# A change to a kernel

A Trainium2 kernel in raw Bass. Each change is traced through the code before it is run; then its result is given, and at the end why.

## The inputs

From the reference program:

~~~python
kernel_name = 'mk_prb_d2_jaxref_r8_d898b8'
~~~

The reference program's inputs, by name, type and shape:

~~~text
L0_attn_x: float32 [4, 512, 256]
L0_attn_w_q: float32 [256, 256]
L0_attn_w_k: float32 [256, 64]
L0_attn_w_v: float32 [256, 64]
L0_attn_w_o: float32 [256, 256]
L0_attn_attn_norm_w: float32 [256]
L0_attn_moe_norm_w: float32 [256]
L0_attn_gate_w: float32 [256, 8]
L0_attn_w1: float32 [8, 256, 128]
L0_attn_w3: float32 [8, 256, 128]
L0_attn_w2: float32 [8, 128, 256]
L0_ffn_W1: float32 [7, 256, 256]
L0_ffn_Wg: float32 [7, 256, 256]
L0_ffn_W2: float32 [7, 256, 256]
L0_ffn_Ws1: float32 [256, 256]
L0_ffn_Wsg: float32 [256, 256]
L0_ffn_Ws2: float32 [256, 256]
L0_ffn_gate_w: float32 [256, 7]
L0_ffn_gate_b: float32 [7]
L0_ffn_biases: float32 [7]
L1_attn_w_qkv: float32 [768, 256]
L1_attn_w_proj: float32 [256, 256]
L1_attn_b_proj: float32 [256]
L1_ffn_W_fc: float32 [1024, 256]
L1_ffn_W_proj: float32 [256, 1024]
~~~

## The kernel

This version passes the check below. Parts that the changes do not touch are left out, as marked.

~~~python
import concourse.bass as bass
from concourse import mybir
from contextlib import ExitStack
F32 = mybir.dt.float32
FR = mybir.dt.float32r
BF16 = mybir.dt.bfloat16
ALU = mybir.AluOpType
ACT = mybir.ActivationFunctionType
AX = mybir.AxisListType
P = 128
B, L, D = 4, 512, 256
NT = L // P
T = B * NT
DK = D // P
HQ, HKV, HD = 16, 4, 16
REP = HQ // HKV
QK = (HQ + HKV) * HD
QKV = QK + HKV * HD
EPS = 1e-5
BIG = -1e30
NE = 8
GW = 8 * (2 * B - 1)
HF, HM = 256, 128
H2, D2 = 8, 32
HID = 1024
HB = HID // P
GROUP = 64
NG = HID * D // P // GROUP
FEPS = 2.0 ** -23
TERN_EDGE = 257 / 512
PARTS = 6
ROWS = PARTS * HD
AUG = ROWS + HD
U0 = 4 * P
class Ring:
    def __init__(self, depth, uses):
        self.depth, self.total = depth, len(uses)
        self.index, self.by, self.count = {}, [], {"act": 0, "dve": 0}
        for r, (name, who) in enumerate(uses):
            self.index[name] = r
            self.count[who] += 1
            self.by.append((who, self.count[who]))
        assert self.total % depth == 0
    def written(self, b, name):
        return self.total * b + self.index[name] + 1
    def full(self, b, name):
        return self.total * (b + 1) + self.index[name] + 1
SHARE = (4, 2, 1, 1)
P1 = [(g, t, range(j, j + SHARE[t])) for g in range(HKV) for t in range(NT) for j in range(0, REP, SHARE[t])]
P2 = [(g, kb, range(j, j + SHARE[3 - kb])) for g in range(HKV) for kb in range(NT)
      for j in range(0, REP, SHARE[3 - kb])]
P2_LAST = [max(n for n, (g, kb, _) in enumerate(P2) if NT * g + kb == s) for s in range(HQ)]
QT_DVE, MT_DVE = (1, 3, 5), (1, 3, 5, 7)
AV_LAG = 2
RING1 = Ring(3, [(("qkv", t), "act") for t in range(NT)]
             + [(("kt", g), "dve") for g in range(HKV)]
             + [(("qt", i), "dve" if i in QT_DVE else "act") for i in range(HQ // 2)]
             + [(("p1", n), "dve") for n in range(len(P1))]
             + [(("mt", i), "dve" if i in MT_DVE else "act") for i in range(HQ // 2)]
             + [(("p2", n), "act") for n in range(len(P2))]
             + [(("ot", t), "dve") for t in range(NT)]
             + [(("ao", k), "dve") for k in range(DK)]
             + [(("wo", t), "dve") for t in range(NT // 2)])
LAYER2 = ([("kv", t) for t in range(NT)] + [("h", 0), ("q", 0), ("q", 1), ("hi", 0), ("h", 1), ("lo", 0), ("vk", 0)]
          + [("h", 2), ("hi", 1), ("y", 0), ("lo", 1)] + [("o1", t) for t in range(NT)]
          + [("hi", 2), ("h", 3), ("lo", 2), ("y", 1), ("ot", 0), ("ot", 1)]
          + [("hi", 3), ("h", 4), ("lo", 3), ("y", 2), ("hi", 4), ("h", 5), ("lo", 4), ("y", 3)]
          + [("hi", 5), ("h", 6), ("lo", 5), ("y", 4), ("hi", 6), ("h", 7), ("lo", 6), ("y", 5)]
          + [("hi", 7), ("pr", 0), ("pr", 1), ("lo", 7), ("y", 6), ("pr", 2), ("pr", 3), ("y", 7), ("sum", 0), ("fin", 0)])
RING2 = Ring(5, [(s, "act" if s[0] in ("kv", "q") else "dve") for s in LAYER2
                 if s[0] in ("kv", "q", "vk", "h", "o1", "ot", "pr")])
KEEP = 3
SLOTS = 50
PLACES = dict(start=1, qkv=1, rope=4, split0=5, split1=2, qt=(2, 5, 7), p1=(1, 3, 5, 7, 9), p0=1, negm=2, mt=(2, 4), p2=(), av=1, ot=1,
              ao=2, wo=1)
def layer1_body():
    slot = [0]
    body = []
    def experts(n):
        for _ in range(n):
            if slot[0] < SLOTS:
                body.append(("x", slot[0]))
                slot[0] += 1
    experts(PLACES["start"])
    body += [("qkv", t) for t in range(NT)]
    experts(PLACES["qkv"])
    body.append(("rope", 0))
    experts(PLACES["rope"])
    body.append(("split", 0))
    experts(PLACES["split0"])
    body.append(("split", 1))
    body.append(("w", 1))
    experts(PLACES["split1"])
    for g in range(HKV):
        body.append(("kt", g))
    for i in range(HQ // 2):
        body.append(("qt", i))
        if i in PLACES["qt"]:
            experts(1)
    experts(PLACES["p0"])
    for n in range(len(P1)):
        body.append(("p1", n))
        if n % 11 in PLACES["p1"]:
            experts(1)
    body.append(("negm", 0))
    body.append(("w", 2))
    experts(PLACES["negm"])
    for i in range(HQ // 2):
        body.append(("mt", i))
        if i in PLACES["mt"]:
            experts(1)
    for n in range(len(P2)):
        body.append(("p2", n))
        if n in PLACES["p2"]:
            experts(1)
        if n in P2_LAST[AV_LAG:]:
            body.append(("av", P2_LAST.index(n) - AV_LAG))
    experts(PLACES["av"])
    body += [("av", s) for s in range(HQ - AV_LAG, HQ)]
    experts(PLACES["ot"])
    for t in range(NT):
        body.append(("ot", t))
    experts(PLACES["ao"])
    body += [("ao", k) for k in range(DK)]
    experts(PLACES["wo"])
    body += [("wo", t) for t in range(NT // 2)]
    experts(SLOTS)
    body += [("norm", 0)]
    return body
BODY1 = layer1_body()
def build(nc, x, cs, mask, ident, tri, w_qkv, w_o, anw, mnw, gate_f, gate_m, gate_b, bias_f,
          w_ffn, w_moe, w_qkv2, b_proj2, w_tern, out):
    ctx, att, first, late, raws, exp, acts = (ExitStack() for _ in range(7))
    def mem(name, shape, dt=F32, where=ctx):
        return where.enter_context(nc.sbuf_tensor(name, shape, dt))
    def sem(name):
        return ctx.enter_context(nc.semaphore(name))
    with ctx:
        acc = mem("acc", [P, T, D])
        xn = mem("xn", [P, T, D])
        xTh = mem("xTh", [P, DK, B * L], FR)
        xTl = mem("xTl", [P, DK, B * L], FR)
        idf = mem("idf", [P, P])
        idb = mem("idb", [P, P], BF16)
        tri_s = mem("tri_s", [P, 8, 8])
        mnw_s = mem("mnw_s", [P, DK])
        halves = mem("halves", [P, T])
        st6 = mem("st6", [P, T, 6])
        mv = mem("mv", [P, T, 2])
        var_e = mem("var_e", [P, T])
        rstd = mem("rstd", [P, T])
        r1 = mem("r1", [P, T])
        small = mem("small", [P, T])
        small2 = mem("small2", [P, T])
        comb = [mem(f"comb{i}", [P, T, NE]) for i in range(2)]
        gh = [mem(f"gh{i}", [P, DK, GW], FR) for i in range(2)]
        gl = [mem(f"gl{i}", [P, DK, GW], FR) for i in range(2)]
        graw = mem("graw", [P, 2, DK, GW])
# ... lines 159 to 195 left out
        PT = [v.rearrange("p (j q) -> p j q", j=REP) for v in
# ... lines 197 to 244 left out
        PS = [ctx.enter_context(nc.psum_tensor(f"PS{i}", [P, 512], F32)) for i in range(8)]
        OACC = PS[3]
        YB, SUMS = PS[5:7], PS[7]
# ... lines 248 to 264 left out
        XS = [{n: sem(f"expert_{n}_{i}") for n in ("raw_in", "split", "g_full", "u_full", "silu", "t_done",
# ... lines 266 to 272 left out
        w2_hi, pool_body1, pool_body3, dve_body3 = map(sem, ["w2_hi", "pool_body1", "pool_body3", "dve_body3"])
        for s in XS:
            s["scaled"] = sem("scaled_" + ("f", "m")[XS.index(s)])
        held = [sem("held_act"), sem("held_pool")]
        y_full, y_out, stored, yout_free, acts_set = map(sem, ["y_full", "y_out", "stored", "yout_free", "acts_set"])
        lgT = [c[0:8 * B, 0:L] for c in (gcmp[1], gcmq[1][:, :])]
        block = ctx.enter_context(nc.Block())
        def flat(t):
            return t[:, :, :].rearrange("p k c -> p (k c)")
        tb2, traw2 = (v[:, :, :, :].rearrange("p a g c -> p (a g) c") for v in (tb, traw))
        tabs2, tsc2, tth2 = (v[:, :, :].rearrange("p a g -> p (a g)") for v in (tabs, tscb, tth))
        def rope_views(i):
            def pairs(v):
                return v.rearrange("p t (h c two) -> p t h c two", c=HD // 2, two=2)
            src, dst = pairs(qkv[:, :, :]), pairs(rq[:, :, :])
            shape = [P, NT, HQ + HKV, HD // 2]
            cos, sin = (cs_s[:, c, :, :].rearrange("p t (o c) -> p t o c", o=1).to_broadcast(shape) for c in (0, 1))
            tmp = rt[i][:, :, :].rearrange("p t (h c) -> p t h c", c=HD // 2)
            return src[:, :, :, :, 0], src[:, :, :, :, 1], cos, sin, dst[:, :, :, :, i], tmp
        O_CREDIT = 4
        class Chain:
            def __init__(self, eng, semaphore, base=0):
                self.eng, self.sem, self.base, self.n = eng, semaphore, base, 0
            def __call__(self, instruction):
                instruction.then_inc(self.sem, 1)
                self.n += 1
                self.eng.wait_ge(self.sem, self.base + self.n)
        def hold(eng, counted):
            eng.sem_inc(counted, 1)
        def ring_done(ring, i, b, r):
            who, n = ring.by[r]
            return a_free[i][who], ring.count[who] * b + n + ring.count[who]
        def wait_full(eng, ring, i, b, name):
            eng.wait_ge(a_full[i], ring.full(b, name))
            return PS[ring.index[name] % ring.depth]
        def wait_done(eng, ring, i, b, name):
            eng.wait_ge(*ring_done(ring, i, b, ring.index[name]))
        def take_bank(eng, ring, i, b, name):
            r = ring.index[name]
            if r >= ring.depth:
                eng.wait_ge(*ring_done(ring, i, b, r - ring.depth))
            else:
                who, n = ring.by[ring.total - ring.depth + r]
                eng.wait_ge(a_free[i][who], ring.count[who] * b + n)
            return PS[r % ring.depth]
        def emptied(ins, ring, i, name):
            who, _ = ring.by[ring.index[name]]
            ins.then_inc(a_free[i][who], 1)
        def three(eng, psum, pairs, first=True, last=True):
            n = 0
            for (ah, al, bh, bl) in pairs:
                for lhs, rhs in ((ah, bh), (ah, bl), (al, bh)):
                    ins = eng.matmul(psum, lhs, rhs, start=first and n == 0, stop=last and n == 3 * len(pairs) - 1)
                    n += 1
            return ins
        BANKS = [dict(g=[PS[4]], u=[PS[5]], o=[[PS[6], PS[7]]]),
                 dict(g=[PS[0], PS[1]], u=[PS[2], PS[3]], o=[[PS[4], PS[5]], [PS[6], PS[7]]])]
        BLOCKS = [HF // P, HM // P]
        HALVES = [8 * BLOCKS[0], 8 * BLOCKS[1]]
        def w_view(i, q, which):
            W = (Wh, Wl)[which][q]
            if i == 0:
                v = W[:, :].rearrange("p (m k c) -> p m k c", m=3, k=2)
                return v[:, 0], v[:, 1], v[:, 2]
            v = W[:, 0:4 * HM].rearrange("p (k m c) -> p m k c", m=2, k=2)
            return v[:, 0], v[:, 1], W[:, 4 * HM:4 * HM + D].rearrange("p (k c) -> p k c", k=1)
        def pe_up(eng, i, b, n, m, gate):
            s, q, c = XS[i], n // 4, n % 4
            h = BLOCKS[i] * n + m
            banks = BANKS[i]["g" if gate else "u"]
            if gate and m == 0 and c == 0:
                eng.wait_ge(s["split"], 2 * b + q + 1)
            eng.wait_ge(s["silu" if gate else "t_done"], HALVES[i] * b + h + 1)
            bank = banks[h % len(banks)]
            j = 0 if gate else 1
            wh, wl = w_view(i, q % 2, 0)[j], w_view(i, q % 2, 1)[j]
            cols = slice(m * P, m * P + P)
            tok = slice(c * L, c * L + L)
            ins = three(eng, bank[:, :], [(wh[:, k, cols], wl[:, k, cols], xTh[:, k, tok], xTl[:, k, tok])
                                          for k in range(DK)])
            ins.then_inc(s["g_full" if gate else "u_full"], 1)
        def pe_down(eng, i, b, n, part):
            s, q = XS[i], n // 4
            eng.wait_ge(s["lo_done"], HALVES[i] * b + BLOCKS[i] * (n + 1) + 2)
            eng.wait_ge(s["acc_done"], 16 * b + 2 * n + part + 1)
            if part == 0:
                eng.wait_ge(log_out, i + 1)
            bank = BANKS[i]["o"][n % len(BANKS[i]["o"])][part]
            wh, wl = w_view(i, q, 0)[2], w_view(i, q, 1)[2]
            for ti in range(2):
# ... lines 363 to 367 left out
        def act_silu(eng, i, b, h):
            s = XS[i]
            eng.wait_ge(s["g_full"], HALVES[i] * b + h + 1)
            eng.wait_ge(s["lo_done"], HALVES[i] * b + h + 1)
            g = BANKS[i]["g"]
            eng.activation(hid_t[h % 2][:, :], g[h % len(g)][:, :], ACT.Silu).then_inc(s["silu"], 1)
        def act_hi(eng, i, b, h):
            s, n, m = XS[i], h // BLOCKS[i], h % BLOCKS[i]
            eng.wait_ge(s["t_done"], HALVES[i] * b + h + 1 + len(BANKS[i]["u"]))
            eng.wait_ge(s["o_full"], 16 * b + 2 * n - 2 + O_CREDIT)
            eng.activation(hid_h[n % 2][m][:, :], hid_t[h % 2][:, :], ACT.Copy).then_inc(s["hi_done"], 1)
        def dve_product(eng, i, b, h):
            s = XS[i]
            eng.wait_ge(s["u_full"], HALVES[i] * b + h + 1)
            eng.wait_ge(s["silu"], HALVES[i] * b + h + 1 + len(BANKS[i]["g"]))
            u = BANKS[i]["u"]
            eng.tensor_tensor(hid_t[h % 2][:, :], hid_t[h % 2][:, :], u[h % len(u)][:, :], ALU.mult)\
               .then_inc(s["t_done"], 1)
        def pool_lo(eng, i, b, h):
            s, n, m = XS[i], h // BLOCKS[i], h % BLOCKS[i]
            eng.wait_ge(s["hi_done"], HALVES[i] * b + h + 1)
            eng.tensor_tensor(hid_l[n % 2][m][:, :], hid_t[h % 2][:, :], hid_h[n % 2][m][:, :].bitcast(F32),
                              ALU.subtract).then_inc(s["lo_done"], 1)
        def dve_add(eng, i, b, n, part):
            s, q, c = XS[i], n // 4, n % 4
            eng.wait_ge(s["o_full"], 16 * b + 2 * n + part + 1 + O_CREDIT)
            eng.wait_ge(s["acc_done"], 16 * b + 2 * n + part + 1)
            bank = BANKS[i]["o"][n % len(BANKS[i]["o"])][part]
            for ti in range(2):
                t = NT * c + 2 * part + ti
                w = comb[i][:, t, 2 * b + q:2 * b + q + 1] if isinstance(b, int) else \
                    comb[i][:, t, bass.ds(2 * b + q, 1)]
                ins = eng.scalar_tensor_tensor(out=acc[:, t, :], in0=bank[:, ti * D:(ti + 1) * D], scalar=w,
                                               in1=acc[:, t, :], op0=ALU.mult, op1=ALU.add)
            ins.then_inc(s["acc_done"], 1)
        def expert_step(i, k, who, eng, b, last=False):
# ... lines 404 to 414 left out
            else:
                todo = {0: [("g", n, 0), ("silu", 2 * n)],
                        1: [("u", n, 0), ("product", 2 * n)],
                        2: [("down", n - 1, 0), ("hi", 2 * n)],
                        3: [("g", n, 1), ("silu", 2 * n + 1), ("lo", 2 * n), ("add", n - 1, 0)],
                        4: [("u", n, 1), ("product", 2 * n + 1)],
                        5: [("down", n - 1, 1), ("hi", 2 * n + 1), ("add", n - 1, 1)]}[s]
                if s == 0 and n > 0:
                    todo = [("lo", 2 * n - 1)] + todo
                if s == 5 and n == 7:
                    todo.remove(("hi", 15))
            for what, a, *r in todo:
                if a < 0:
                    continue
                if who == "pe" and what in ("g", "u"):
                    pe_up(eng, i, b, a, r[0], what == "g")
                elif who == "pe" and what == "down":
                    pe_down(eng, i, b, a, r[0])
                elif who == "act" and what == "silu":
                    act_silu(eng, i, b, a)
                elif who == "act" and what == "hi":
                    act_hi(eng, i, b, a)
                elif who == "dve" and what == "product":
                    dve_product(eng, i, b, a)
                elif who == "pool" and what == "lo":
                    pool_lo(eng, i, b, a)
                elif who == "dve" and what == "add":
                    dve_add(eng, i, b, a, r[0])
        STATS = (20, 24, 28)
        MOE_FIRST, MOE_STEPS = range(-8, 0), 4 * 8
        def bodies(eng):
            with eng.Fori(0, B - 1) as b:
                yield b, False
            yield B - 1, True
        def dve_stats(eng, f, b, link):
            if f == 0:
                eng.wait_ge(x_in[b], 16)
            else:
                eng.wait_ge(XS[1]["acc_done"], 16 * (B - 1) + 2 * (B + b) + 2 + 4)
            for t in range(NT * b, NT * b + NT):
                ins = eng.bn_stats(st6[:, t, :], acc[:, t, :])
            link(ins)
            for t in range(NT * b, NT * b + NT):
                ins = eng.bn_aggr(mv[:, t, :], st6[:, t, :])
            link(ins)
            mine = slice(NT * b, NT * b + NT)
            eng.tensor_scalar(var_e[:, mine], mv[:, mine, 1], EPS, None, ALU.add).then_inc(var_ready, 1)
        def dve_normalise(eng, f, b):
            eng.wait_ge(rstd_ready, (0, None, B + 1)[f] + b + 1)
            for t in range(NT * b, NT * b + NT):
                ins = eng.tensor_scalar(xn[:, t, :], acc[:, t, :], mv[:, t, 0:1], rstd[:, t:t + 1],
                                        ALU.subtract, ALU.mult)
            ins.then_inc(norm_ready, 1)
        def front_bank(b, k):
            return PS[(DK * b + k) % 6]
        def pe_front(eng, f):
            if f == 1:
                eng.wait_ge(hm_ready, B)
                eng.wait_ge(XS[0]["acc_done"], 16 * B + 2)
            if f == 2:
                eng.wait_ge(XS[1]["acc_done"], 16 * B + 4)
            for b in range(B):
                if f == 0:
# ... lines 478 to 482 left out
                for k in range(DK):
# ... lines 484 to 486 left out
                    ins.then_inc(tr_full, 1)
                if f < 2 and b > 0:
                    pe_logits(eng, f, b - 1)
            if f < 2:
                pe_logits(eng, f, B - 1)
        def pe_logits(eng, f, b):
            eng.wait_ge(tr_done, 2 * B * f + DK * (b + 1))
            if b == 0:
                eng.wait_ge(gates_set, 1)
            n, place = 0, slice(8 * (B - 1 - b), 8 * (2 * B - 1 - b))
            for k in range(DK):
                tok = slice(b * L, (b + 1) * L)
                for g, xt in ((gh, xTh), (gl, xTh), (gh, xTl)):
                    ins = eng.matmul(PS[7][0:8 * B, :], g[f][:, k, place], xt[:, k, tok],
                                     start=b == 0 and n == 0, stop=b == B - 1 and n == 5)
                    n += 1
            ins.then_inc(lt_full, 1)
        def pe_logits_back(eng, f):
            eng.wait_ge(lt_out, f + 1)
            for t in range(NT):
                ins = eng.transpose(PS[6][:, t * 8 * B:(t + 1) * 8 * B], lgT[f][:, t * P:(t + 1) * P],
                                    idf[0:8 * B, 0:8 * B])
            ins.then_inc(log_full, 1)
        def act_front(eng, f):
            for b in range(B):
                for k in range(DK):
                    eng.wait_ge(tr_full, 2 * B * f + 2 * b + k + 1)
                    scale = mnw_s[:, k:k + 1] if f == 1 else 1.0
                    eng.activation(xTh[:, k, b * L:(b + 1) * L], front_bank(b, k)[:, :], ACT.Copy,
                                   scale=scale).then_inc(tr_hi, 1)
        def act_route(eng, f):
            eng.wait_ge(log_out, f + 1)
            eng.activation(gexp[:, :, 0:7 + f], glog[:, :, 0:7 + f], ACT.Exp).then_inc(exp_ready, 1)
        def act_logits(eng, f):
            eng.wait_ge(lt_full, B * (f + 1))
            eng.activation(lgT[f], PS[7][0:8 * B, :], ACT.Copy).then_inc(lt_out, 1)
        def dve_front_split(eng, f):
            for b in range(B):
                for k in range(DK):
                    eng.wait_ge(tr_hi, 2 * B * f + 2 * b + k + 1)
                    low, bank = xTl[:, k, b * L:(b + 1) * L], front_bank(b, k)[:, :]
                    high = xTh[:, k, b * L:(b + 1) * L].bitcast(F32)
                    if f == 1:
                        ins = eng.scalar_tensor_tensor(out=low, in0=bank, scalar=mnw_s[:, k:k + 1], in1=high,
                                                       op0=ALU.mult, op1=ALU.subtract)
                    else:
                        ins = eng.tensor_tensor(low, bank, high, ALU.subtract)
                    ins.then_inc(tr_done, 1)
# ... lines 535 to 574 left out
        def split_weights(who, eng, i, b, j):
            s, W, n = XS[i], j % 2, (6 * HF, 4 * HM + D)[i]
            if who == "act":
                eng.wait_ge(s["raw_in"], 32 * b + 16 * j + 16)
                if j > 0:
                    eng.wait_ge(s["o_full"], 16 * b + 8 * (j - 1) + O_CREDIT)
                eng.activation(Wh[W][:, 0:n], wraw[:, 0:n], ACT.Copy).then_inc(s["w_hi"], 1)
            else:
                eng.wait_ge(s["w_hi"], 2 * b + j + 1)
                eng.tensor_tensor(Wl[W][:, 0:n], wraw[:, 0:n], Wh[W][:, 0:n].bitcast(F32), ALU.subtract)\
                   .then_inc(s["split"], 1)
        def load_expert(sp, i, b, j):
            s, n = XS[i], (6 * HF, 4 * HM + D)[i]
            if j > 0:
                sp.wait_ge(s["split"], 2 * b + j)
            src = (w_ffn, w_moe)[i]
            row = src[2 * b + j] if isinstance(b, int) else src[bass.ds(2 * b + j, 1)].rearrange("o p c -> p (o c)")
            sp.dma_start(wraw[:, 0:n], row).then_inc(s["raw_in"], 16)
        @block.sync
        def _(sp):
# ... lines 595 to 598 left out
            def load_columns(parts, b, loaded):
                for part, own in zip((xTh, xTl), parts):
                    cols = slice(b * L, (b + 1) * L) if isinstance(b, int) else bass.ds(b * L, L)
                    sp.dma_start(own[:, :, :].bitcast(F32), part[:, :, :].bitcast(F32)[:, :, cols])\
                        .then_inc(loaded, 16)
# ... lines 604 to 612 left out
            load_expert(sp, 0, B - 1, 2)
            sp.wait_ge(XS[0]["split"], NE + 1)
            load_expert(sp, 1, 0, 0)
            sp.wait_ge(hm_ready, B)
# ... lines 617 to 619 left out
            for b, last in bodies(sp):
                load_expert(sp, 1, b, 1)
                if not last:
                    load_expert(sp, 1, b, 2)
            sp.wait_ge(XS[1]["split"], NE)
            sp.wait_ge(tr_done, 4 * B + DK)
            load_columns((xd_h, xd_l), 0, xd_in)
# ... lines 627 to 632 left out
        def _(act):
# ... lines 634 to 644 left out
            for i in range(2):
                act.sem_inc(XS[i]["silu"], len(BANKS[i]["g"]))
            act.wait_ge(const_in, n_const)
            act.wait_ge(ident_in, 16)
# ... lines 649 to 663 left out
            with act.Fori(0, B) as b:
                for name, k in BODY1:
                    if name == "x":
                        expert_step(0, k, "act", act, b)
# ... lines 668 to 686 left out
                    elif (name, k) == ("split", 1):
# ... lines 688 to 692 left out
                        ins.then_inc(split_m, 1)
                    elif name == "qt" and k not in QT_DVE:
                        bank = wait_full(act, RING1, 0, b, (name, k))
                        emptied(act.activation(qT[0:ROWS, 2 * k:2 * k + 2, :],
                                               bank[0:ROWS, :].bitcast(BF16).rearrange("p (h l) -> p h l", h=2),
                                               ACT.Copy), RING1, 0, (name, k))
                    elif name == "mt" and k not in MT_DVE:
                        bank = wait_full(act, RING1, 0, b, (name, k))
                        emptied(act.activation(qT[ROWS:AUG, 2 * k:2 * k + 2, :],
                                               bank[ROWS:AUG, :].bitcast(BF16).rearrange("p (h l) -> p h l", h=2),
                                               ACT.Copy), RING1, 0, (name, k))
                    elif name == "p2":
                        g, kb, heads = P2[k]
                        s, w = NT * g + kb, L - kb * P
                        bank = wait_full(act, RING1, 0, b, (name, k))
                        if g > 0 and heads[0] == 0:
                            act.wait_ge(av_done, HQ * b + s - 3)
                        emptied(act.activation(PT[kb][:, heads[0]:heads[-1] + 1, :],
                                               bank[:, 0:len(heads) * w].rearrange("p (j q) -> p j q", q=w),
                                               ACT.Exp, scale=HD ** -0.5), RING1, 0, (name, k))
                    elif name == "ao":
                        bank = wait_full(act, RING1, 0, b, (name, k))
                        act.activation(aoT_h[:, k, :], bank[:, :], ACT.Copy).then_inc(ao_hi, 1)
                    elif name == "wo":
                        wait_done(act, RING1, 0, b, (name, k))
                        for t in (2 * k, 2 * k + 1):
                            act.activation(oTs[:, t, 0:D], x1[:, t, :], ACT.Square, accum_out=ssq[:, t:t + 1])\
                               .then_inc(ssq_ready, 1)
            act.wait_ge(XS[0]["o_full"], 16 * B + O_CREDIT)
            split_weights("act", act, 1, 0, 0)
            act_front(act, 1)
            act_logits(act, 1)
            for k in MOE_FIRST:
                expert_step(1, k, "act", act, 0)
            act_route(act, 1)
            act.wait_ge(l2_in, 48)
            for b, last in bodies(act):
                for k in range(MOE_STEPS):
                    expert_step(1, k, "act", act, b, last)
                    if k == 1:
                        split_weights("act", act, 1, b, 1)
                    if k == 17 and not last:
                        split_weights("act", act, 1, b, 2)
                    if k == 7:
                        hold(act, held[0])
                        act.activation(flat(wq2_h)[:, bass.ds(b * 512, 512)], wq2[:, bass.ds(b * 512, 512)],
                                       ACT.Copy).then_inc(w2_hi, 1)
                    if k == 11:
                        hold(act, held[0])
                        act.activation(tb2[:, bass.ds(b * 16, 16), :], traw2[:, bass.ds(b * 16, 16), :],
                                       ACT.Copy).then_inc(tern_in, 1)
                    if k == 14:
                        act.wait_ge(tern_in, b + 1)
                        act.wait_ge(tern_ready, b + 1)
                        hold(act, held[0])
                        act.activation(tsg[:, :, :], tb2[:, bass.ds(b * 16, 16), :], ACT.Sign).then_inc(tern_sgn, 1)
            for i in range(4):
                act.wait_ge(tt_full, i + 1)
                dst = w1T[:, i, :] if i < 2 else w2T[:, 4 * (i - 2):4 * (i - 1), :]
                src = PS[i][:, :].bitcast(BF16)
                if i >= 2:
                    src = src.rearrange("p (h d) -> p h d", d=D)
                act.activation(dst, src, ACT.Copy).then_inc(tt_out, 1)
            act_front(act, 2)
            with act.Fori(0, B) as b:
                for name, k in LAYER2:
                    if name == "kv":
                        bank = wait_full(act, RING2, 1, b, (name, k))
                        act.activation(k2[:, k, :], bank[:, 0:D], ACT.Relu)
                        emptied(act.activation(v2[:, k, :, 0:D2], bank[:, D:2 * D].rearrange("p (h c) -> p h c", c=D2),
                                               ACT.Copy), RING2, 1, (name, k))
                    elif name == "q":
                        bank = wait_full(act, RING2, 1, b, (name, k))
                        emptied(act.activation(q2T[:, k, :], bank[:, :], ACT.Relu), RING2, 1, (name, k))
                    elif name == "h":
                        bank = wait_full(act, RING2, 1, b, (name, k))
                        act.wait_ge(h_sq, HB * b + k + 1)
                        act.wait_ge(h_lo, HB * b + k + 1)
                        act.activation(ht[k % KEEP][:, :], bank[:, :], ACT.Relu).then_inc(relu_done, 1)
                    elif name == "hi":
                        wait_done(act, RING2, 1, b, ("h", k))
                        act.wait_ge(y_full, HB * b + k + 1)
                        act.activation(hh[k % KEEP][:, :], ht[k % KEEP][:, :], ACT.Copy).then_inc(h_hi, 1)
                    elif name == "ot":
                        bank = wait_full(act, RING2, 1, b, (name, k))
                        act.activation(oT_h[:, k, :], bank[:, :], ACT.Copy).then_inc(ot_hi, 1)
        @block.gpsimd
        def _(pool):
# ... lines 781 to 783 left out
            for i in range(2):
                pool.sem_inc(XS[i]["lo_done"], 2)
            def pool_rstd(before, b):
                mine = slice(NT * b, NT * b + NT)
                pool.wait_ge(var_ready, before + b + 1)
                pool.tensor_tensor(rstd[:, mine], var_e[:, mine], halves[:, 0:NT], ALU.pow).then_inc(rstd_ready, 1)
# ... lines 790 to 806 left out
            with pool.Fori(0, B) as b:
                for name, k in BODY1:
                    if name == "x":
                        expert_step(0, k, "pool", pool, b)
                    elif name == "w":
                        split_weights("pool", pool, 0, b, k)
                    elif name == "rope":
# ... lines 814 to 821 left out
                        pool.memset(qs[:, :, :, 6, :], 0.0).then_inc(pad_zero, 1)
                    elif name == "av":
                        kb = k % NT
                        pool.wait_ge(*ring_done(RING1, 0, b, RING1.index[("p2", P2_LAST[k])]))
                        hold(pool, held[1])
                        diag = PT[kb][:, :, 0:P]
# ... lines 828 to 835 left out
            for b, last in bodies(pool):
                for k in range(MOE_STEPS):
                    expert_step(1, k, "pool", pool, b, last)
                    if last and k - 1 in STATS:
                        pool_rstd(B + 1, STATS.index(k - 1))
                    if k == 1:
                        split_weights("pool", pool, 1, b, 1)
# ... lines 843 to 847 left out
                    if k == 17 and not last:
                        split_weights("pool", pool, 1, b, 2)
            pool.wait_ge(XS[1]["acc_done"], 16 * B + 4)
            pool.wait_ge(XS[1]["o_full"], 16 * B + O_CREDIT)
            pool.wait_ge(XS[1]["split"], NE)
            pool.memset(bd[:, :, :], 0.0)
            pool.memset(ones[:, :], 1.0)
# ... lines 855 to 884 left out
        def _(dve):
# ... lines 886 to 888 left out
                dve.sem_inc(XS[i]["t_done"], len(BANKS[i]["u"]))
# ... lines 890 to 905 left out
            with dve.Fori(0, B) as b:
                chain = Chain(dve, dve_body1, CHAIN1 * b)
                for name, k in BODY1:
# ... lines 909 to 926 left out
                    elif name == "kt":
                        bank = wait_full(dve, RING1, 0, b, (name, k))
                        emptied(dve.tensor_copy(kT[0:ROWS, k, :], bank[0:ROWS, 0:L // 2].bitcast(BF16)),
                                RING1, 0, (name, k))
                    elif name == "qt" and k in QT_DVE:
                        bank = wait_full(dve, RING1, 0, b, (name, k))
                        emptied(dve.tensor_copy(qT[0:ROWS, 2 * k:2 * k + 2, :],
                                                bank[0:ROWS, :].bitcast(BF16).rearrange("p (h l) -> p h l", h=2)),
                                RING1, 0, (name, k))
                    elif name == "mt" and k in MT_DVE:
                        bank = wait_full(dve, RING1, 0, b, (name, k))
                        emptied(dve.tensor_copy(qT[ROWS:AUG, 2 * k:2 * k + 2, :],
                                                bank[ROWS:AUG, :].bitcast(BF16).rearrange("p (h l) -> p h l", h=2)),
                                RING1, 0, (name, k))
                    elif name == "p1":
                        g, t, heads = P1[k]
                        h, w = REP * g + heads[0], (t + 1) * P
                        bank = wait_full(dve, RING1, 0, b, (name, k))
                        emptied(dve.tensor_reduce(mx[:, t, h:h + len(heads)],
                                                  bank[:, 0:len(heads) * w].rearrange("p (j q) -> p j q", q=w),
                                                  AX.X, ALU.max), RING1, 0, (name, k))
                    elif name == "negm":
                        pads = qs[:, :, :, 6, :]
                        wait_done(dve, RING1, 0, b, ("p1", len(P1) - 1))
                        dve.wait_ge(pad_zero, b + 1)
                        chain(dve.tensor_scalar(mx[:, :, :], mx[:, :, :], -1.0, None, ALU.mult))
# ... lines 953 to 955 left out
                        dve.tensor_copy(pads[:, :, :, 2], mx[:, :, :]).then_inc(negm_ready, 1)
                    elif name == "av" and k % NT == NT - 1:
                        dve.wait_ge(av_done, HQ * b + k + 1)
                        dve.tensor_copy(oTs[:, k // NT, :], OACC[:, :]).then_inc(o_out, 1)
                    elif name == "ot":
                        bank = wait_full(dve, RING1, 0, b, (name, k))
                        v = bank[:, :].rearrange("p (h c) -> p h c", c=32)
# ... lines 963 to 977 left out
                    elif name == "norm":
                        dve.wait_ge(ssq_ready, NT * b + NT)
                        dve.tensor_scalar(ve2[:, :], ssq[:, :], 1.0 / D, EPS, ALU.mult, ALU.add).then_inc(ve2_ready, 1)
                        dve.wait_ge(XS[0]["acc_done"], 16 * b + 18)
                        mine = acc[:, bass.ds(NT * b, NT), :]
                        chain(dve.tensor_tensor(mine, mine, x1[:, :, :], ALU.add))
                        dve.wait_ge(r2_ready, b + 1)
                        for t in range(NT):
                            ins = dve.tensor_scalar(xn[:, bass.ds(NT * b + t, 1), :], x1[:, t, :], r2[:, t:t + 1],
                                                    None, ALU.mult)
                        ins.then_inc(hm_ready, 1)
            assert chain.n == CHAIN1, chain.n
            dve_front_split(dve, 1)
            for k in MOE_FIRST:
                expert_step(1, k, "dve", dve, 0)
            dve_route(dve, 1, link)
            for b, last in bodies(dve):
                chain = Chain(dve, dve_body3, CHAIN3 * b)
                for k in range(MOE_STEPS):
                    expert_step(1, k, "dve", dve, b, last)
                    if last and k in STATS:
                        dve_stats(dve, 2, STATS.index(k), link)
                    if last and k - 2 in STATS:
                        dve_normalise(dve, 2, STATS.index(k - 2))
                    quarter, gs = tb2[:, bass.ds(b * 16, 16), :], bass.ds(b * 16, 16)
                    def groups(v):
                        return v[:, gs].rearrange("p (g o) -> p g o", o=1).to_broadcast([P, 16, GROUP])
                    if k == 13:
                        dve.wait_ge(tern_in, b + 1)
                        chain(dve.tensor_reduce(tabs2[:, gs], quarter, AX.X, ALU.add, apply_absolute_value=True))
                    if k == 14:
                        chain(dve.tensor_scalar(tsc2[:, gs], tabs2[:, gs], 1.0 / GROUP, 1e-8, ALU.mult, ALU.max))
                        chain(dve.tensor_scalar(tth2[:, gs], tsc2[:, gs], TERN_EDGE, None, ALU.mult))
                    if k == 17:
                        dve.wait_ge(tern_sgn, b + 1)
                        chain(dve.tensor_tensor(tone[:, :, :], quarter, tsg[:, :, :], ALU.mult))
                    if k == 19:
                        chain(dve.tensor_tensor(tone[:, :, :], tone[:, :, :], groups(tth2), ALU.is_gt))
                    if k == 23:
                        chain(dve.tensor_tensor(quarter, tone[:, :, :], tsg[:, :, :], ALU.mult))
                    if k == 27:
                        dve.tensor_tensor(quarter, quarter, groups(tsc2), ALU.mult).then_inc(tern_ready, 1)
            assert chain.n == CHAIN3, chain.n
            dve_stats(dve, 2, B - 1, link)
            dve_normalise(dve, 2, B - 1)
            dve_front_split(dve, 2)
            dve.wait_ge(biased, 1)
            with dve.Fori(0, B) as b:
                chain = Chain(dve, dve_body2, CHAIN2 * b)
                for name, k in LAYER2:
                    if name == "h":
                        bank = wait_full(dve, RING2, 1, b, (name, k))
                        dve.wait_ge(relu_done, HB * b + k + 1)
                        emptied(dve.tensor_tensor(ht[k % KEEP][:, :], ht[k % KEEP][:, :], bank[:, :], ALU.mult),
                                RING2, 1, (name, k))
                    elif name == "lo":
                        dve.wait_ge(h_hi, HB * b + k + 1)
                        dve.tensor_tensor(hl[k % KEEP][:, :], ht[k % KEEP][:, :], hh[k % KEEP][:, :].bitcast(F32),
                                          ALU.subtract).then_inc(h_lo, 1)
                    elif name == "vk":
                        bank = wait_full(dve, RING2, 1, b, (name, k))
                        w = D2 + 2
                        for m in range(DK):
                            for j in range(4):
                                c = j * w
                                ins = dve.tensor_copy(bd[32 * j:32 * j + 32, m, c:c + w],
                                                      bank[32 * j:32 * j + 32, 4 * w * m + c:4 * w * m + c + w])
                        emptied(ins, RING2, 1, (name, k))
                    elif name == "o1":
# ... lines 1047 to 1050 left out
                        emptied(dve.tensor_tensor(o1[:, k, :].rearrange("p (h c) -> p h c", c=D2), v[:, :, 0:D2],
                                                  rn2[:, k, :].rearrange("p (h o) -> p h o", o=1)
                                                  .to_broadcast([P, H2, D2]), ALU.mult), RING2, 1, (name, k))
                    elif name == "ot":
                        bank = wait_full(dve, RING2, 1, b, (name, k))
                        dve.wait_ge(ot_hi, DK * b + k + 1)
# ... lines 1057 to 1064 left out
                    elif name == "fin":
# ... lines 1066 to 1074 left out
                        ins.then_inc(y_out, 1)
            assert chain.n == CHAIN2, chain.n
        @block.tensor
        def _(pe):
            pe.sem_inc(a_full[0], RING1.total)
            pe.sem_inc(a_full[1], RING2.total)
            pe.sem_inc(XS[0]["o_full"], O_CREDIT)
            pe.sem_inc(XS[1]["o_full"], O_CREDIT)
            pe.sem_inc(y_full, KEEP)
            pe.wait_ge(ident_in, 16)
# ... lines 1085 to 1088 left out
            with pe.Fori(0, B) as b:
                for name, k in BODY1:
# ... lines 1091 to 1116 left out
                    elif name == "p1":
# ... lines 1118 to 1122 left out
                        bank = take_bank(pe, RING1, 0, b, (name, k))
                        for n, j in enumerate(heads):
                            c = n * (t + 1) * P
                            pe.matmul(bank[:, c + t * P:c + (t + 1) * P], idb[:, :], mask_s[:, :], start=True,
# ... lines 1127 to 1131 left out
                    elif name == "mt":
                        if k == 0:
                            pe.wait_ge(negm_ready, b + 1)
                        bank = take_bank(pe, RING1, 0, b, (name, k))
                        for j in range(2):
                            for t in range(NT):
                                n = (j * NT + t) * P // 2
                                h = 2 * k + j
                                ins = pe.transpose(bank[ROWS:AUG, n:n + P // 2].bitcast(BF16),
                                                   qs[:, t, h, 6, :], idb[:, :],
                                                   tile_position=(0, ROWS))
                        ins.then_inc(a_full[0], 1)
                    elif name == "p2":
                        g, kb, heads = P2[k]
                        if k == 0:
                            wait_done(pe, RING1, 0, b, ("mt", HQ // 2 - 1))
                            wait_done(pe, RING1, 0, b, ("mt", HQ // 2 - 2))
                        bank = take_bank(pe, RING1, 0, b, (name, k))
                        w = L - kb * P
                        for n, j in enumerate(heads):
                            ins = pe.matmul(bank[:, n * w:(n + 1) * w], kT[0:AUG, g, kb * P:(kb + 1) * P],
                                            qT[0:AUG, REP * g + j, kb * P:L], start=True, stop=True)
                        ins.then_inc(a_full[0], 1)
                    elif name == "av":
                        g, kb = divmod(k, NT)
                        if kb == 0:
                            pe.wait_ge(o_out, HKV * b + g + 1)
                        pe.wait_ge(sel_done, HQ * b + k + 1)
                        for j in range(REP):
                            ins = pe.matmul(OACC[32 * j:32 * j + 32, kb * P:L], vaug[:, kb, g, :],
                                            PT[kb][:, j, :], start=kb == 0, stop=kb == NT - 1,
                                            tile_position=(0, 32 * j), skip_group_check=True)
                        ins.then_inc(av_done, 1)
                    elif name == "ot":
                        if k == 0:
                            pe.wait_ge(o_out, HKV * b + HKV + 1)
                        bank = take_bank(pe, RING1, 0, b, (name, k))
                        for g in range(HKV):
                            ins = pe.transpose(bank[:, g * P:(g + 1) * P], oTs[:, g, k * P:(k + 1) * P], idf[:, :])
                        ins.then_inc(a_full[0], 1)
                    elif name == "ao":
                        if k == 0:
                            wait_done(pe, RING1, 0, b, ("ot", NT - 1))
                        bank = take_bank(pe, RING1, 0, b, (name, k))
                        for t in range(NT):
                            ins = pe.transpose(bank[:, t * P:(t + 1) * P], ao[:, t, k * P:(k + 1) * P], idf[:, :])
                        ins.then_inc(a_full[0], 1)
                    elif name == "wo":
                        if k == 0:
                            wait_done(pe, RING1, 0, b, ("ao", DK - 1))
                        bank = take_bank(pe, RING1, 0, b, (name, k))
                        for t in (2 * k, 2 * k + 1):
                            tok = slice(t * P, t * P + P)
                            ins = three(pe, bank[:, t % 2 * D:(t % 2 + 1) * D],
                                        [(aoT_h[:, c, tok], aoT_l[:, c, tok], wo_h[:, c, :], wo_l[:, c, :])
# ... lines 1187 to 1196 left out
            pe.wait_ge(tern_ready, B + 1)
            pe.wait_ge(XS[1]["silu"], 8 * B + 2)
            pe.wait_ge(XS[1]["t_done"], 8 * B + 2)
            for i in range(4):
                for n in range(8):
                    if i < 2:
                        src = tb[:, 0].rearrange("p g c -> p (g c)")[:, n * D + i * P:n * D + i * P + P]
                    else:
                        hb, kd = 4 * (i - 2) + n // 2, n % 2
                        src = tb[:, 1].rearrange("p g c -> p (g c)")[:, kd * HID + hb * P:kd * HID + hb * P + P]
                    ins = pe.transpose(PS[i][:, n * P // 2:(n + 1) * P // 2].bitcast(BF16), src, idb[:, :])
                ins.then_inc(tt_full, 1)
            pe.wait_ge(tt_out, 4)
# ... lines 1210 to 1213 left out
            with pe.Fori(0, B) as b:
                for name, k in LAYER2:
# ... lines 1216 to 1237 left out
                    elif name == "o1":
# ... lines 1239 to 1246 left out
                        ins.then_inc(a_full[1], 1)
                    elif name == "ot":
                        if k == 0:
                            wait_done(pe, RING2, 1, b, ("o1", NT - 1))
# ... lines 1251 to 1263 left out
                    elif name == "pr":
                        if k == 0:
                            wait_done(pe, RING2, 1, b, ("ot", DK - 1))
                        bank = take_bank(pe, RING2, 1, b, (name, k))
                        three(pe, bank[:, 0:D], [(oT_h[:, c, tok], oT_l[:, c, tok], wq2_h[:, c, 3 * D:4 * D],
# ... lines 1269 to 1289 left out
def kernel(**inputs):
# ... lines 1291 to 1294 left out
    def rows(w):
        return np.ascontiguousarray(w.reshape(-1, P, w.shape[-1]).transpose(1, 0, 2))
    def experts(per_expert):
        e = [np.concatenate([m.reshape(P, -1) for m in ms], 1) for ms in per_expert]
        return np.ascontiguousarray(np.stack(e + e[:1]))
# ... lines 1300 to 1304 left out
    def pad(v, n, before=0):
        return np.pad(v, [(0, 0)] * (v.ndim - 1) + [(before, n - before - v.shape[-1])])
# ... lines 1307 to 1325 left out
    for name, v in arrays.items():
        feeds[name + "_dram"] = v = np.ascontiguousarray(v)
        args[name] = nc.dram_tensor(name + "_dram", v.shape, mybir.dt.from_np(v.dtype), kind="ExternalInput").ap()
    out = nc.dram_tensor("out_dram", (B, L, D), F32, kind="ExternalOutput").ap()
# ... lines 1330 to 1332 left out
~~~

## The check

Each version is built for the chip and then run in the instruction-level simulator with its race detector on. The run must end, and the outputs must be finite and agree with the reference within bounds. A version can fail by a data race, a semaphore race, a deadlock, NaN or inf, wrong values, a read of memory that it has not written, or a refusal by the build. The simulator fills memory that was never written with NaN and refuses most reads of bytes that still belong to an earlier tile.

## Change 1, to the kernel above

~~~diff
--- before.py
+++ after.py
@@ -128,6 +128,9 @@
     body += [("norm", 0)]
     return body
 BODY1 = layer1_body()
+U_STEPS = [i for i, (name, k) in enumerate(BODY1) if name == "x" and k < 48 and k % 3 == 1]
+U_BEFORE = sum(i < BODY1.index(("av", 0)) for i in U_STEPS)
+assert not any(BODY1.index(("av", 0)) < i < BODY1.index(("ot", 0)) for i in U_STEPS)
 def build(nc, x, cs, mask, ident, tri, w_qkv, w_o, anw, mnw, gate_f, gate_m, gate_b, bias_f,
           w_ffn, w_moe, w_qkv2, b_proj2, w_tern, out):
     ctx, att, first, late, raws, exp, acts = (ExitStack() for _ in range(7))
@@ -325,7 +328,7 @@
                     ins = eng.matmul(psum, lhs, rhs, start=first and n == 0, stop=last and n == 3 * len(pairs) - 1)
                     n += 1
             return ins
-        BANKS = [dict(g=[PS[4]], u=[PS[5]], o=[[PS[6], PS[7]]]),
+        BANKS = [dict(g=[PS[4]], u=[PS[5], OACC], o=[[PS[6], PS[7]]]),
                  dict(g=[PS[0], PS[1]], u=[PS[2], PS[3]], o=[[PS[4], PS[5]], [PS[6], PS[7]]])]
         BLOCKS = [HF // P, HM // P]
         HALVES = [8 * BLOCKS[0], 8 * BLOCKS[1]]
@@ -440,7 +443,7 @@
                     pool_lo(eng, i, b, a)
                 elif who == "dve" and what == "add":
                     dve_add(eng, i, b, a, r[0])
-        STATS = (20, 24, 28)
+        STATS = (22, 25, 28)
         MOE_FIRST, MOE_STEPS = range(-8, 0), 4 * 8
         def bodies(eng):
             with eng.Fori(0, B - 1) as b:
@@ -737,11 +740,11 @@
                         hold(act, held[0])
                         act.activation(flat(wq2_h)[:, bass.ds(b * 512, 512)], wq2[:, bass.ds(b * 512, 512)],
                                        ACT.Copy).then_inc(w2_hi, 1)
-                    if k == 11:
+                    if k == 3:
                         hold(act, held[0])
                         act.activation(tb2[:, bass.ds(b * 16, 16), :], traw2[:, bass.ds(b * 16, 16), :],
                                        ACT.Copy).then_inc(tern_in, 1)
-                    if k == 14:
+                    if k == 5:
                         act.wait_ge(tern_in, b + 1)
                         act.wait_ge(tern_ready, b + 1)
                         hold(act, held[0])
@@ -1002,20 +1005,20 @@
                     quarter, gs = tb2[:, bass.ds(b * 16, 16), :], bass.ds(b * 16, 16)
                     def groups(v):
                         return v[:, gs].rearrange("p (g o) -> p g o", o=1).to_broadcast([P, 16, GROUP])
-                    if k == 13:
+                    if k == 5:
                         dve.wait_ge(tern_in, b + 1)
                         chain(dve.tensor_reduce(tabs2[:, gs], quarter, AX.X, ALU.add, apply_absolute_value=True))
-                    if k == 14:
+                    if k == 6:
                         chain(dve.tensor_scalar(tsc2[:, gs], tabs2[:, gs], 1.0 / GROUP, 1e-8, ALU.mult, ALU.max))
                         chain(dve.tensor_scalar(tth2[:, gs], tsc2[:, gs], TERN_EDGE, None, ALU.mult))
-                    if k == 17:
+                    if k == 9:
                         dve.wait_ge(tern_sgn, b + 1)
                         chain(dve.tensor_tensor(tone[:, :, :], quarter, tsg[:, :, :], ALU.mult))
-                    if k == 19:
+                    if k == 11:
                         chain(dve.tensor_tensor(tone[:, :, :], tone[:, :, :], groups(tth2), ALU.is_gt))
-                    if k == 23:
+                    if k == 14:
                         chain(dve.tensor_tensor(quarter, tone[:, :, :], tsg[:, :, :], ALU.mult))
-                    if k == 27:
+                    if k == 18:
                         dve.tensor_tensor(quarter, quarter, groups(tsc2), ALU.mult).then_inc(tern_ready, 1)
             assert chain.n == CHAIN3, chain.n
             dve_stats(dve, 2, B - 1, link)
@@ -1156,6 +1159,8 @@
                         g, kb = divmod(k, NT)
                         if kb == 0:
                             pe.wait_ge(o_out, HKV * b + g + 1)
+                        if k == 0:
+                            pe.wait_ge(XS[0]["t_done"], 2 * 8 * b + U_BEFORE + len(BANKS[0]["u"]))
                         pe.wait_ge(sel_done, HQ * b + k + 1)
                         for j in range(REP):
                             ins = pe.matmul(OACC[32 * j:32 * j + 32, kb * P:L], vaug[:, kb, g, :],
~~~

### Trace

**1. The hunks.**
- Module level: `U_STEPS`, `U_BEFORE` and an assertion over `BODY1`.
- `BANKS[0]["u"]`: from `[PS[5]]` to `[PS[5], OACC]`, and `OACC = PS[3]`. Counts on `XS[0]["t_done"]` move with `len(...)`.
- `STATS`: (20, 24, 28) to (22, 25, 28). Touches `acc`, `st6`, `mv`, `var_ready`, `rstd_ready`, `xn`.
- ACT: the `tb2` copy moves from k 11 to 3, the Sign from 14 to 5. Touches `tern_in`, `tern_ready`, `tern_sgn`, `tsg`.
- DVE: ternary stages 13, 14, 17, 19, 23, 27 become 5, 6, 9, 11, 14, 18.
- PE: a `t_done` wait is added at `av` 0.

**2. Does the assertion hold, and what is `U_BEFORE`?** Expert slots are placed thus: start x0; qkv x1; rope x2-5; split0 x6-10; split1 x11-12; qt x13-15; p0 x16. `P1` has 1+2+4+4 = 11 entries per g, 44 in all, and five residues of 11 give 20 slots: x17-36. Then negm x37-38 and mt x39-40. `p2=()` gives none. `experts(PLACES["av"])` gives x41, among the `av` entries, and `experts(PLACES["ot"])` gives x42, before `("ot", 0)`. 41 % 3 = 2 and 42 % 3 = 0, so neither is a u step. x43-44 precede ao, x45 precedes wo, x46-49 follow. The assertion passes. Slots 1, 4, ..., 40 give `U_BEFORE` = 14, halves h = 0..13. The remaining u steps are x43 (h=14) and x46 (h=15).

**3. Counts on `t_done`.** `dve.sem_inc(XS[i]["t_done"], len(BANKS[i]["u"]))` now starts it at 2 for i=0. `pe_up` waits for `16*b + h + 1`. At b=0: h=0 needs 1 and h=1 needs 2, both open. h=2 needs 3, which is product 0 done, the last reader of PS[5]. h=3 needs 4, product 1 done, the last reader of PS[3]. At b=1, h=0 needs 17 = 2+15, product 14 of trip 0 (bank PS[5]); h=1 needs 18, product 15 (PS[3]). `HALVES[0]` = 16 is even, so parity carries over trips. `act_hi` waits for `h + 1 + 2`, exactly product h. DVE remains the only printed incrementer.

**4. Is data reuse in `hid_t` still protected?** PE may now fill u(h+1) before product h. `act_silu` writes `hid_t[h % 2]` only after `lo_done` reaches h+1 from its initial 2, so lo of h-2 is done. The product waits for its own `u_full` and its own silu. The old one-bank wait protected nothing in this buffer. `Wh`/`Wl` reuse waits on `o_full`, which follows the u matmuls because the Trainium skill (TensorE: Matmul & The Clock Gate) states that matmuls complete in program order.

**5. PS[3] before the first u(1).** `front_bank` uses PS[(2b+k) % 6], including PS[3] at b=1, k=1. ACT reads it before `tr_hi`, and DVE reads it before `tr_done`. `pe_logits` for the last batch waits for `tr_done` ≥ 8 on PE before the body. Both readers are finished by then. The omitted parts of `pe_front` are not needed for this.

**6. From u to av on PS[3].** h=13 goes to PS[3] at x40. Does anything stop av 0 from writing during product 13? The new wait is 16b + 14 + 2 = 16b+16. At b=0 the count is 2 plus products; 16 means 14 products, h=0..13, exactly those issued. At b=3 it is 64, against 2+48+14 = 64. Every read of PS[3] is complete. The av matmuls with `kb == 0` then cover columns 0:512 in each quadrant with `start=True`. The Trainium skill (PSUM) says that a first matmul clears the bits for bank and written quadrants, so bits left by the u group do no harm. No u step falls between, so the kb 0..3 accumulation is undisturbed.

**7. Can that wait deadlock?** Products 0..13 lie in DVE's body before av 0. Their u and g matmuls precede it on PE, and their silus, with the hi and lo that these wait for, belong to slots ≤ 40 on ACT and Pool. ACT's first `av_done` wait is at s=4: value 16b+1, for a p2 entry after `("av", 0)` in the body, since av 0 follows the last p2 of s=2. None of the 14 products waits for an av.

**8. From av back to u.** h=15 writes PS[3] at x46. DVE's last copy of `OACC` is the one at k=15, incrementing `o_out`. PE at `ot` 0 waits for `o_out` ≥ 4b+5, the value that the fourth copy gives if the start is 1 (the wait 4b+1 at g=0 implies it). x46 comes after `ot` 0, so the write is ordered. h=14 uses PS[5]. After the loop, `pe_front(1)` writes PS[3] only after `acc_done` 16B+2; the last down also waited for lo of half 15, hence product 15. No `OACC` read remains either.

**9. `STATS`.** `dve_stats` for b=0 waits for 48+8+2+4 = 62. With the start of 4 implied by the final 16B+4, this is 58 adds, through n=4 of the last trip: final for chunk 0. For b=1 it is 64 (n=5), and for b=2 it is 66 (n=6). The new places 22, 25, 28 are no earlier than 20, 24, 28, so the DVE adds needed are already issued before them. Pool's `k - 1` gives 23, 26, 29, and normalise gives 24, 27, 30. Would DVE at 24 wait for a Pool blocked behind it? Pool must finish steps ≤ 23, whose printed form depends on products of already issued steps. The i=1 schedule is in the omitted part of `expert_step`, so its exact phase cannot be checked; a Pool step would have to depend on a DVE step more than one later. All three `STATS` are below 32, so the `var_ready`, `rstd_ready` and `link` totals do not change.

**10. Ternary, trip 0.** `act.wait_ge(l2_in, 48)` precedes the loop, so `traw2` is loaded before k=3. ACT writes the quarter and raises `tern_in` to 1. DVE at 5 waits for 1 and reduces it. ACT at 5 waits for `tern_in` 1 and `tern_ready` 1 (the later wait of B+1 implies a start of 1), then writes `tsg`. Both only read the quarter. DVE at 9 waits for `tern_sgn` 1, so the write into `quarter` at 14 follows ACT's read. The stages 6, 9, 11, 14 are chained, and 18 follows the chained 14.

**11. Ternary, trips 1 and 3.** ACT at k=5 of b=1 waits for `tern_ready` 2, raised at DVE k=18 of trip 0, after the `tsg` read at 14. So `tsg` is not overwritten early. The copy at k=3 touches slice 16..31 only, while DVE may still be in 0..15. In trip 3 the last increment gives 5 = B+1, PE's wait. Chain calls still total 1+2+1+1+1 = 6 per trip, so the `CHAIN3` assertion is not moved. ACT 3 → DVE 5, ACT 5 → DVE 9 and DVE 18 → next ACT 5 form no cycle.

**12. Earlier first writes.** `tb`, `tsg` and `tone` are now written from k=3, 5, 9. Their allocation is left out, as are `dve_route` and part of `kernel`. Any overlap with routing scratch cannot be judged. For attention storage, ACT is past `act_front(1)`, whose transposes follow PE's `hm_ready` B wait, after DVE's last layer-1 body. Dtypes, shapes and engines of the moved operations do not change, and `OACC[:, :]` is a full fp32 bank like PS[5].

**13. Weighing.** No printed line gives a fault. The riskiest new access is the u matmul of h=13 in PS[3] and its DVE read just before av; `16b + U_BEFORE + 2` closes it, and `o_out` ≥ 4b+5 closes the return. Remaining doubt lies in unseen aliasing of the ternary buffers and the omitted MoE step table. The forecast is that the version passes.

Verdict before the run: it passes the check (chance of passing: 88 in 100).

### Result

The version passed the check.

## Why change 1 passed

A near version deadlocked:

~~~text
DeadlockException: Deadlock detected!
simulate(): machine quiescent with 10 timeline(s) still parked — deadlock:
  The program has branches, so an instruction said to be still to come may never run.
  Core 0: PL is stuck at I-1397 (TensorTensor, kernel.py:859): norm_ready (Sem113) is 7 and must be >= 8. Everything found on this core that adds to it has run; DVE I-2980 (TensorScalarPtr, kernel.py:465) is the last in program order.
  Core 0: PE is stuck at I-5378 (EventSemaphore, just before kernel.py:485): norm_ready (Sem113) is 7 and must be >= 8. Everything found on this core that adds to it has run; DVE I-2980 (TensorScalarPtr, kernel.py:465) is the last in program order.
[cut]
~~~

From that version to this one:

~~~diff
--- before.py
+++ after.py
@@ -129,4 +129,7 @@
     return body
 BODY1 = layer1_body()
+U_STEPS = [i for i, (name, k) in enumerate(BODY1) if name == "x" and k < 48 and k % 3 == 1]
+U_BEFORE = sum(i < BODY1.index(("av", 0)) for i in U_STEPS)
+assert not any(BODY1.index(("av", 0)) < i < BODY1.index(("ot", 0)) for i in U_STEPS)
 def build(nc, x, cs, mask, ident, tri, w_qkv, w_o, anw, mnw, gate_f, gate_m, gate_b, bias_f,
           w_ffn, w_moe, w_qkv2, b_proj2, w_tern, out):
@@ -326,5 +329,5 @@
                     n += 1
             return ins
-        BANKS = [dict(g=[PS[4]], u=[PS[5]], o=[[PS[6], PS[7]]]),
+        BANKS = [dict(g=[PS[4]], u=[PS[5], OACC], o=[[PS[6], PS[7]]]),
                  dict(g=[PS[0], PS[1]], u=[PS[2], PS[3]], o=[[PS[4], PS[5]], [PS[6], PS[7]]])]
         BLOCKS = [HF // P, HM // P]
@@ -441,5 +444,5 @@
                 elif who == "dve" and what == "add":
                     dve_add(eng, i, b, a, r[0])
-        STATS = (22, 26, 30)
+        STATS = (22, 25, 28)
         MOE_FIRST, MOE_STEPS = range(-8, 0), 4 * 8
         def bodies(eng):
@@ -1157,4 +1160,6 @@
                         if kb == 0:
                             pe.wait_ge(o_out, HKV * b + g + 1)
+                        if k == 0:
+                            pe.wait_ge(XS[0]["t_done"], 2 * 8 * b + U_BEFORE + len(BANKS[0]["u"]))
                         pe.wait_ge(sel_done, HQ * b + k + 1)
                         for j in range(REP):
~~~

The change moves `STATS` to `(22, 25, 28)`. This is where it could most easily have broken, because `STATS` places three things: `dve_stats` at `k in STATS`, `pool_rstd` at `k - 1 in STATS` and `dve_normalise` at `k - 2 in STATS`. `MOE_STEPS` is `4 * 8`, so k ends at 31. The new values put the normalisations at 24, 27 and 30, all of them emitted.

In the near version `(22, 26, 30)` puts them at 24, 28 and 32. At 32 the unrolled loop has ended, so the instruction for batch 2 is never built. `dve_stats` at 30 and `pool_rstd` at 31 still exist. `ins.then_inc(norm_ready, 1)` then runs four times for f=0 and three times for f=2 (0, 1, and `B - 1` after the loop), giving 7. The message says the same: `norm_ready` is 7 and must be >= 8, with every increment found already run, and PE and Pool park on it.

The rule comes from the code: each k-offset test must hit inside `range(MOE_STEPS)` once for each of batches 0 to 2; batch `B - 1` is handled after the loop. The other differing lines do not touch `norm_ready`. The PS[3] sharing is ordered by the added `t_done` wait before av 0 and by `o_out` on the way back; no run of a version without that wait is shown.

On a chip. No chip run of this version is shown, and a pass in the simulator leaves that open.

The trace in hindsight. The forecast was right. Step 9 lists the normalisations at "24, 27, 30", the fact that mattered here, but does not compare them with the last k, 31. Its closing reason, "All three `STATS` are below 32", is too weak a test: 22, 26 and 30 meet it too, and the total that failed there, `norm_ready`, is missing from its list. The needed bound is `STATS` + 2 below 32. Recounted and correct: `U_BEFORE` 14, the wait of 64 at b=3, and 6 chain calls per trip. Step 9's phase argument, step 10's claim that `l2_in` covers `traw2` and step 12's aliasing doubt rested on left-out lines; the pass settles them for the simulator only.

To carry over. When a tuple of step numbers in an unrolled loop is moved, add every offset at which it is tested (`k - 1`, `k - 2`) to its largest entry, compare with the last k, and recount the semaphore each test feeds.
